# A change to a kernel

A Trainium2 kernel in raw Bass. Each change is traced through the code before it is run; then its result is given, and at the end why.

## The reference

~~~python
import numpy as np
import jax
import jax.numpy as jnp
def _softmax(x, axis=-1):
    return jax.nn.softmax(x, axis=axis)
def _gelu(x):
    return jax.nn.gelu(x, approximate=True)
def _silu(x):
    return jax.nn.silu(x)
def _sigmoid(x):
    return jax.nn.sigmoid(x)
def _layernorm(x, axis=-1, eps=1e-5):
    m = jnp.mean(x, axis=axis, keepdims=True)
    v = jnp.var(x, axis=axis, keepdims=True)
    return (x - m) / jnp.sqrt(v + eps)
def _scatter_add(tgt, idx, src, axis=0):
    return tgt.at[idx].add(src)
def _segment_sum(src, seg, n):
    return jax.ops.segment_sum(src, seg, n)
kernel_name = 'mk_conv_seq_d1_conv_nchw512_dae8b6'
def setup_inputs(seed: int = 0):
    np.random.seed(seed)
    _w = jnp.asarray
    def _rec_inputs():
        import jax
        import jax.numpy as jnp
        _gk = jax.random.key(seed)
        x = 7.22e-05 + 1 * jax.random.normal(jax.random.fold_in(_gk, 1), (16, 512, 32, 32), jnp.float32)
        return x
    x = _rec_inputs()
    def _L0_conv_setup():
        import jax, jax.numpy as jnp
        import numpy as np
        N_HEADS = 8
        key = jax.random.key(seed)
        k1, k2, k3 = jax.random.split(key, 3)
        B, C, H, W = (16, 512, 32, 32)
        x = jax.random.normal(k1, (B, C, H, W), dtype=jnp.float32)
        w_qkv = jax.random.normal(k2, (C, 3 * C), dtype=jnp.float32) * C ** (-0.5)
        b_qkv = jnp.zeros((3 * C,), dtype=jnp.float32)
        w_proj = jax.random.normal(k3, (C, C), dtype=jnp.float32) * C ** (-0.5)
        b_proj = jnp.zeros((C,), dtype=jnp.float32)
        return {'x': x, 'w_qkv': w_qkv, 'b_qkv': b_qkv, 'w_proj': w_proj, 'b_proj': b_proj}
    _L0_conv_all = _L0_conv_setup()
    _L0_conv_in = {k: v for k, v in _L0_conv_all.items() if k in ('w_qkv', 'b_qkv', 'w_proj', 'b_proj', )}
    del _L0_conv_all
    return {
        "x": x,
        "L0_conv_w_qkv": _L0_conv_in["w_qkv"],
        "L0_conv_b_qkv": _L0_conv_in["b_qkv"],
        "L0_conv_w_proj": _L0_conv_in["w_proj"],
        "L0_conv_b_proj": _L0_conv_in["b_proj"],
    }
def reference(x, L0_conv_w_qkv, L0_conv_b_qkv, L0_conv_w_proj, L0_conv_b_proj):
    import jax
    import jax.numpy as jnp
    def _L0_conv_ref(x, w_qkv, b_qkv, w_proj, b_proj):
        import jax, jax.numpy as jnp
        import numpy as np
        N_HEADS = 8
        B, C, H, W = x.shape
        S = H * W
        d_k = C // N_HEADS
        scale = d_k ** (-0.5)
        xr = x.reshape(B, C, S).transpose(0, 2, 1)
        qkv = (xr @ w_qkv + b_qkv).reshape(B, S, N_HEADS, 3 * d_k)
        q, k, v = jnp.split(qkv, 3, axis=-1)
        attn = jnp.einsum('bihd,bjhd->bijh', q, k) * scale
        attn = jax.nn.softmax(attn, axis=2)
        out = jnp.einsum('bijh,bjhd->bihd', attn, v).reshape(B, S, N_HEADS * d_k)
        out = out @ w_proj + b_proj
        out = out.transpose(0, 2, 1).reshape(B, C, H, W)
        return out + x
    def _gn(v, G=32, eps=1e-5):
        B_, C_, H_, W_ = v.shape
        g = v.reshape(B_, G, C_ // G, H_, W_)
        m = jnp.mean(g, axis=(2, 3, 4), keepdims=True)
        s = jnp.var(g, axis=(2, 3, 4), keepdims=True)
        return ((g - m) / jnp.sqrt(s + eps)).reshape(v.shape)
    def _ln_c(v, eps=1e-6):
        m = jnp.mean(v, axis=1, keepdims=True)
        s = jnp.var(v, axis=1, keepdims=True)
        return (v - m) / jnp.sqrt(s + eps)
    def _ln_t(v, eps=1e-5):
        m = jnp.mean(v, axis=-1, keepdims=True)
        s = jnp.var(v, axis=-1, keepdims=True)
        return (v - m) / jnp.sqrt(s + eps)
    def _to_tokens(v):
        B_, C_, H_, W_ = v.shape
        return v.reshape(B_, C_, H_ * W_).transpose(0, 2, 1)
    def _from_tokens(t, like):
        B_, C_, H_, W_ = like.shape
        return t.transpose(0, 2, 1).reshape(B_, C_, H_, W_)
    x = _L0_conv_ref(x, L0_conv_w_qkv, L0_conv_b_qkv, L0_conv_w_proj, L0_conv_b_proj)
    return x
_drawn_inputs = setup_inputs
def setup_inputs(seed=0):
    import zlib
    import numpy as np
    out = dict(_drawn_inputs(seed))
    spreads = {'L0_conv_b_qkv': (0.0, 0.1), 'L0_conv_b_proj': (0.0, 0.1)}
    factors = {}
    for name, (base, spread) in spreads.items():
        noise = np.random.default_rng([zlib.crc32(name.encode()), seed]).standard_normal(out[name].shape)
        drawn = base * np.exp(spread * noise) if base else spread * noise
        out[name] = jnp.asarray(drawn.astype(out[name].dtype))
    for name, factor in factors.items():
        out[name] = (out[name] * factor).astype(out[name].dtype)
    return out
~~~

## The kernel

This version passes the check below. Lines that stand in the diff are not repeated here, as marked.

~~~python
import concourse.bass as bass
from concourse import mybir
from contextlib import ExitStack
def attention_kernel(nc, x, w_qkv, b_qkv, w_proj, b_proj, ident, out):
    f32, f32r = mybir.dt.float32, mybir.dt.float32r
    ACT = mybir.ActivationFunctionType
    ALU = mybir.AluOpType
    AXX = mybir.AxisListType.X
    P = 128
    BATCH, C, S = x.shape
    HEADS = 8
    D = C // HEADS
    SCALE = float(D) ** -0.5
    KT = C // P
    NH = 2
    HALF = S // NH
    PAIRS = HEADS // 2
    IT = S // P
    UNITS = HEADS * IT
    QT = IT // NH
    QUARTER = 2 * P
    PVS = UNITS // 2
# ... lines 23 to 51 stand in the diff
    def tile_of(t, b, g):
        n, m = g // KT, g % KT
        return t[b, m * P:(m + 1) * P, n * HALF:(n + 1) * HALF]
    ctx = ExitStack()
    with ctx:
        def sb(name, shape, dt=f32):
            return ctx.enter_context(nc.sbuf_tensor(name, shape, dt))
        def sem(name):
            return ctx.enter_context(nc.semaphore(name))
        wqk = [sb(f"wqk_{s}", [P, KT, HEADS, P], f32r) for s in "hl"]
        wv = [sb(f"wv_{s}", [P, KT, HEADS, D], f32r) for s in "hl"]
        wp = [sb(f"wp_{s}", [P, KT, C], f32r) for s in "hl"]
        xs = [sb(f"x_{s}", [P, KT, S], f32r) for s in "hl"]
        q_hl = [sb(f"q_hl{i}", [P, S], f32r) for i in range(2)]
        k_hh = [sb(f"k_hh{i}", [P, S], f32r) for i in range(2)]
        k_ll = [sb(f"k_ll{i}", [P, S], f32r) for i in range(2)]
        v_hl = [sb(f"v_hl{i}", [P, IT, 2, P], f32r) for i in range(2)]
        pt = [sb(f"pt_{s}", [P, 2, IT, QUARTER], f32r) for s in "hl"]
# ... lines 70 to 76 stand in the diff
        idm = sb("idm", [P, P])
        bqk = sb("bqk", [P, HEADS])
        bv = sb("bv", [P, PAIRS])
        bp = sb("bp", [P, KT])
        negmax = sb("negmax", [P, 2])
        sums = sb("sums", [P, 2])
        rinv = sb("rinv", [P, 2])
# ... lines 84 to 89 stand in the diff
        w_loaded = [sem(f"w_loaded{i}") for i in range(2)]
        w_high = sem("w_high")
        w_low = sem("w_low")
        b_scaled = sem("b_scaled")
        ring_loaded = [sem(f"ring_loaded{i}") for i in range(RING)]
        x_high = sem("x_high")
        x_low = sem("x_low")
# ... lines 97 to 103 stand in the diff
        exp_done = sem("exp_done")
        recip_done = sem("recip_done")
        norm_done = sem("norm_done")
        fill_done = sem("fill_done")
        fill_high = sem("fill_high")
        fill_low = sem("fill_low")
        pv_done = sem("pv_done")
        olow_done = sem("olow_done")
        o_done = sem("o_done")
        os_high = sem("os_high")
        os_low = sem("os_low")
        out_done = sem("out_done")
        stored = sem("stored")
# ... lines 117 to 131 stand in the diff
            sp.dma_start(w_stage[:, 0, 0:3 * C], w_qkv[0:P, :]).then_inc(w_loaded[0], 16)
            sp.dma_start(w_stage[:, 1, 0:3 * C], w_qkv[P:2 * P, :]).then_inc(w_loaded[1], 16)
            sp.dma_start(idm[:], ident).then_inc(const_loaded, 16)
            bq = b_qkv.rearrange("(h c) -> c h", c=3 * D)
            sp.dma_start(bqk[:], bq[0:P, :], allow_slow_non_contiguous=True).then_inc(const_loaded, 16)
            bvv = b_qkv.rearrange("(k a c) -> a c k", a=2, c=3 * D)
            for a in range(2):
                sp.dma_start(bv[a * D:(a + 1) * D, :], bvv[a, 2 * D:3 * D, :],
                             allow_slow_non_contiguous=True).then_inc(const_loaded, 16)
            sp.dma_start(bp[:], b_proj.rearrange("(m c) -> c m", c=P),
                         allow_slow_non_contiguous=True).then_inc(const_loaded, 16)
            for c in range(RING, X_CHUNKS):
                sp.wait_ge(x_low, c - RING + 1)
                sp.dma_start(ring[c % RING][:], x_chunk(0, c)).then_inc(ring_loaded[c % RING], 16)
            for k in range(2, KT):
                sp.wait_ge(w_low, 3 * (k - 1))
                sp.dma_start(w_stage[:, k % 2, 0:3 * C],
                             w_qkv[k * P:(k + 1) * P, :]).then_inc(w_loaded[k % 2], 16)
            for k in range(0, KT, 2):
                sp.wait_ge(w_low, 3 * KT if k else 3 * (KT - 1))
                sp.dma_start(w_stage[:, k // 2, 0:2 * C].rearrange("p (k n) -> p k n", k=2),
                             w_proj[k * P:(k + 2) * P, :].rearrange("(k p) n -> p k n", p=P)
# ... lines 154 to 175 stand in the diff
                    sp.wait_ge(x_low, X_CHUNKS * b + 2 * X_CHUNKS)
                else:
                    sp.wait_ge(stored, 16 * OUTS * b + 16)
                for g in range(RING):
                    i = (X_CHUNKS + g) % RING
# ... lines 181 to 187 stand in the diff
                    sp.wait_ge(out_done, OUTS * b + (g + 2))
                    sp.dma_start(tile_of(out, b, g), ring[i][:]).then_inc(stored, 16)
                    if g + RING < OUTS:
                        sp.wait_ge(stored, 16 * OUTS * b + 16 * (g + 2))
                        sp.dma_start(ring[i][:], tile_of(x, b, g + RING)).then_inc(ring_loaded[i], 16)
            with sp.Fori(0, BATCH - 1) as b:
                body(b, True)
            body(BATCH - 1, False)
# ... lines 196 to 220 stand in the diff
                for n in range(NH):
                    for e, kk in enumerate((k_hh, k_ll)):
                        last = nc.tensor.matmul(scores[u % 2][:, n * HALF:(n + 1) * HALF],
                                                q_hl[i][:, it * P:(it + 1) * P],
                                                kk[i][:, n * HALF:(n + 1) * HALF],
                                                start=e == 0, stop=e == 1)
                return last
            def turn(bank, blocks):
                for j, blk in enumerate(blocks):
                    last = nc.tensor.transpose(turned[bank][:, j, :], blk, idm[:])
                return last
            pe.wait_ge(w_low, 3 * KT)
            for i in range(4):
                pe.wait_ge(x_low, KT * (i % 2 + 1))
                if i > 0:
                    pe.wait_ge(qk_low, i)
                project_qk(ps_g, i // 2, i % 2).then_inc(group_done, 1)
            pe.wait_ge(const_loaded, 16 * 5)
            for n in range(NH):
                if n == 0:
                    pe.wait_ge(qk_low, QK0)
                else:
                    pe.wait_ge(vt_done, n)
                project_v(ps_g, 0, n).then_inc(group_done, 1)
# ... lines 245 to 251 stand in the diff
                fill, nqk, nv = FILLS0, QK0, V0
                last_g = "out"
                def g_free():
                    if last_g == "qk":
                        pe.wait_ge(qk_low, QKS * b + nqk)
                    elif last_g == "v":
                        pe.wait_ge(vt_done, VS * b + nv)
                    else:
                        pe.wait_ge(out_done, OUTS * b + 1)
                        pe.wait_ge(qk_low, QKS * b + nqk)
                        pe.wait_ge(vt_done, VS * b + nv)
                def attend(q, part, fills):
                    head, quarter = q // (IT // 2), q % (IT // 2)
                    cols = slice((quarter % 2) * QUARTER, (quarter % 2 + 1) * QUARTER)
                    if part == 0:
                        pe.wait_ge(fill_low, FILLS * b + fills)
                        if q == 0:
                            pe.wait_ge(out_done, OUTS * b + 1)
                        elif q % 2 == 0:
                            pe.wait_ge(o_done, 2 * HEADS * b + q // 2)
                    for jt in range(QT * part, QT * (part + 1)):
                        for e in range(2):
                            last = nc.tensor.matmul(ps_o[:, cols], v_hl[head // 2 % 2][:, jt, head % 2, :],
                                                    pt[e][:, q % 2, jt, :],
                                                    start=jt == 0 and e == 0, stop=jt == IT - 1 and e == 1)
                    if part:
                        last.then_inc(pv_done, 1)
                for h in range(HEADS):
                    for t in range(IT):
                        u = h * IT + t
                        before = fill
                        if more or u + 2 < UNITS:
# ... lines 284 to 310 stand in the diff
                                last_g = kind
                        if (h, t) in V_TURN and (more or not V_TURN[h, t][2]):
                            pe.wait_ge(fill_low, FILLS * b + (fill - 1))
                            pe.wait_ge(vt_done, VS * b + nv)
                            turn(fill % 2, [v_t[:, j * P:(j + 1) * P] for j in range(QT)]
                                 ).then_inc(fill_done, 1)
                            fill += 1
# ... lines 318 to 328 stand in the diff
                    n = g // KT
                    if g % KT == 0:
                        pe.wait_ge(os_low, 2 * KT * b + KT * (n + 1))
                    if g == 0:
# ... lines 333 to 339 stand in the diff
            with pe.Fori(0, BATCH - 1) as b:
                body(b, True)
            body(BATCH - 1, False)
        @block.scalar
        def _(act):
            def exponentials(u, unit):
# ... lines 346 to 354 stand in the diff
            def split_x(c, slot):
                k, n = c % KT, c // KT
                nc.scalar.activation(xs[0][:, k, n * HALF:(n + 1) * HALF], ring[slot][:],
                                     ACT.Copy).then_inc(x_high, 1)
            def v_high(pair, n, bank):
                nc.scalar.activation(v_hl[pair % 2][:, QT * n:QT * (n + 1), :, 0:D],
                                     turned[bank][:].rearrange("p j (a d) -> p j a d", a=2),
                                     ACT.Copy).then_inc(fill_high, 1)
            for c in range(RING):
                act.wait_ge(ring_loaded[c], 16)
                split_x(c, c)
            for k in range(KT):
                act.wait_ge(w_loaded[k % 2], 16 * (k // 2 + 1))
                for part, (dst, scale) in enumerate(((wqk[0][:, k, :, 0:D], SCALE), (wqk[0][:, k, :, D:P], 1.0),
                                                     (wv[0][:, k, :, :], 1.0))):
                    src = w_stage[:, k % 2, 0:3 * C].rearrange("p (h c) -> p h c", h=HEADS)
                    nc.scalar.activation(dst, src[:, :, part * D:(part + 1) * D], ACT.Copy,
                                         scale=scale).then_inc(w_high, 1)
                if k < 2:
                    for c in range(RING + 3 * k, min(RING + 3 * k + 3, X_CHUNKS)):
                        act.wait_ge(ring_loaded[c % RING], 16 * (c // RING + 1))
                        split_x(c, c % RING)
# ... lines 377 to 385 stand in the diff
                    act.wait_ge(fill_done, n)
                stage_v(0)
                if n == 0:
                    act.wait_ge(fill_done, 1)
                    v_high(0, 0, 0)
            for i in range(2):
                act.wait_ge(w_loaded[i], 16 * 3)
                nc.scalar.activation(wp[0][:, 2 * i:2 * i + 2, :],
                                     w_stage[:, i, 0:2 * C].rearrange("p (k n) -> p k n", k=2),
                                     ACT.Copy).then_inc(w_high, 1)
# ... lines 396 to 402 stand in the diff
                    if half_index:
                        act.wait_ge(o_done, 2 * HEADS * b + half_index)
                    nc.scalar.copy(o_low[:], ps_o[D:P, :]).then_inc(olow_done, 1)
                for h in range(HEADS):
                    for t in range(IT):
                        u = h * IT + t
                        for f in range(2):
                            act.wait_ge(fill_done, FILLS * b + (fill + 1))
                            if u == 0 and f == 0:
                                act.wait_ge(group_done, GROUPS * b + GROUPS0)
                            elif u % 2 == 0 and u >= 4 and f == 0:
                                act.wait_ge(pv_done, PVS * b + (u // 2 - 1))
                            col = (u % 2) * P
                            nc.scalar.activation(pt[0][:, u // 2 % 2, QT * f:QT * (f + 1), col:col + P],
                                                 turned[fill % 2][:],
                                                 ACT.Copy).then_inc(fill_high, 1)
# ... lines 419 to 434 stand in the diff
                        if (h, t) in V_TURN and (more or not V_TURN[h, t][2]):
                            act.wait_ge(fill_done, FILLS * b + (fill + 1))
                            v_high(V_TURN[h, t][0], V_TURN[h, t][1], fill % 2)
                            fill += 1
                        for c in X_SPLIT.get((h, t), ()) if more else ():
                            slot = c % RING
                            loads[slot] += 1
                            act.wait_ge(ring_loaded[slot], 16 * LOADS[slot] * b + 16 * loads[slot])
                            split_x(c, slot)
                lower_half_out(2 * HEADS - 1)
                for n in range(NH):
                    for k in range(KT):
# ... lines 447 to 455 stand in the diff
                                             ACT.Copy).then_inc(os_high, 1)
            with act.Fori(0, BATCH - 1) as b:
                body(b, True)
            body(BATCH - 1, False)
        @block.vector
        def _(dve):
            def maximum(u, unit):
                dve.wait_ge(scores_done, unit + 1)
                nc.vector.tensor_reduce(negmax[:, u % 2:u % 2 + 1], scores[u % 2][:], AXX, ALU.max,
                                        negate=True).then_inc(max_done, 1)
# ... lines 466 to 475 stand in the diff
                                        v[:, :, :, 0:D].bitcast(f32), ALU.subtract).then_inc(fill_low, 1)
            dve.wait_ge(const_loaded, 16 * 5)
            nc.vector.tensor_scalar(bqk[0:D, :], bqk[0:D, :], SCALE, None, ALU.mult).then_inc(b_scaled, 1)
            nc.vector.memset(rinv[:], 0.0).then_inc(out_done, 1)
            for k in range(KT):
                src = w_stage[:, k % 2, 0:3 * C].rearrange("p (h c) -> p h c", h=HEADS)
                for part, (hi, lo, scale) in enumerate(
                        ((wqk[0][:, k, :, 0:D], wqk[1][:, k, :, 0:D], SCALE),
                         (wqk[0][:, k, :, D:P], wqk[1][:, k, :, D:P], 1.0),
                         (wv[0][:, k, :, :], wv[1][:, k, :, :], 1.0))):
                    dve.wait_ge(w_high, 3 * k + part + 1)
                    nc.vector.scalar_tensor_tensor(out=lo, in0=src[:, :, part * D:(part + 1) * D], scalar=scale,
                                                   in1=hi.bitcast(f32), op0=ALU.mult,
                                                   op1=ALU.subtract).then_inc(w_low, 1)
# ... lines 490 to 496 stand in the diff
                dve.wait_ge(w_high, 3 * KT + i + 1)
                nc.vector.tensor_tensor(wp[1][:, 2 * i:2 * i + 2, :],
                                        w_stage[:, i, 0:2 * C].rearrange("p (k n) -> p k n", k=2),
                                        wp[0][:, 2 * i:2 * i + 2, :].bitcast(f32),
                                        ALU.subtract).then_inc(w_low, 1)
            for u in range(2):
                maximum(u, u)
            for u in range(2):
                reciprocal(u, u)
            def body(b, more):
                fill, nqk = FILLS0, QK0
                loads = list(LOADS0)
                def whole_out(half_index):
                    head, half = half_index // 2, half_index % 2
                    rows = slice((head % 2) * D, (head % 2 + 1) * D)
                    dve.wait_ge(olow_done, 2 * HEADS * b + (half_index + 1))
                    nc.vector.tensor_tensor(o[rows, head // 2, half * HALF:(half + 1) * HALF], ps_o[0:D, :],
                                            o_low[:], ALU.add).then_inc(o_done, 1)
                for h in range(HEADS):
                    for t in range(IT):
                        u = h * IT + t
                        ahead_unit = more or u + 2 < UNITS
                        if ahead_unit:
                            maximum(u, UNITS * b + (u + 2))
                        for f in range(2):
                            dve.wait_ge(fill_high, FILLS * b + (fill + 1))
                            part = (slice(None), u // 2 % 2, slice(QT * f, QT * (f + 1)),
                                    slice((u % 2) * P, (u % 2 + 1) * P))
                            nc.vector.tensor_tensor(pt[1][part], turned[fill % 2][:], pt[0][part].bitcast(f32),
                                                    ALU.subtract).then_inc(fill_low, 1)
# ... lines 527 to 539 stand in the diff
                            fill += 1
                        for c in X_SPLIT.get((h, t), ()) if more else ():
                            loads[c % RING] += 1
                whole_out(2 * HEADS - 1)
                for n in range(NH):
                    for k in range(KT):
# ... lines 546 to 552 stand in the diff
                            dve.wait_ge(o_done, 2 * HEADS * b + 2 * HEADS)
                        nc.vector.tensor_tensor(os_[1][:, k, n * HALF:(n + 1) * HALF], src,
                                                os_[0][:, k, n * HALF:(n + 1) * HALF].bitcast(f32),
                                                ALU.subtract).then_inc(os_low, 1)
                for g in range(OUTS):
                    slot = (X_CHUNKS + g) % RING
                    loads[slot] += 1
                    group = GROUPS0 + (GROUPS - OUTS) - (0 if more else 6) + g + 1
                    dve.wait_ge(group_done, GROUPS * b + group)
                    dve.wait_ge(ring_loaded[slot], 16 * LOADS[slot] * b + 16 * loads[slot])
                    nc.vector.scalar_tensor_tensor(out=ring[slot][:], in0=(ps_o if g % 2 == 0 else ps_g)[:],
                                                   scalar=bp[:, g % KT:g % KT + 1], in1=ring[slot][:],
                                                   op0=ALU.add, op1=ALU.add).then_inc(out_done, 1)
            with dve.Fori(0, BATCH - 1) as b:
                body(b, True)
            body(BATCH - 1, False)
        @block.gpsimd
        def _(pool):
            def split_x(c, slot):
                k, n = c % KT, c // KT
                cols = slice(n * HALF, (n + 1) * HALF)
                nc.gpsimd.tensor_tensor(xs[1][:, k, cols], ring[slot][:], xs[0][:, k, cols].bitcast(f32),
                                        ALU.subtract).then_inc(x_low, 1)
            def normalise(u, unit):
                pool.wait_ge(recip_done, unit + 1)
                nc.gpsimd.tensor_tensor(probs[u % 2][:], probs[u % 2][:],
                                        rinv[:, u % 2:u % 2 + 1].broadcast_to([P, S]),
                                        ALU.mult).then_inc(norm_done, 1)
            for c in range(X_CHUNKS):
                pool.wait_ge(x_high, c + 1)
                split_x(c, c % RING)
            for u in range(2):
                normalise(u, u)
            def body(b, more):
                for h in range(HEADS):
                    for t in range(IT):
                        u = h * IT + t
                        if more or u + 2 < UNITS:
                            normalise(u, UNITS * b + (u + 2))
                        for c in X_SPLIT.get((h, t), ()) if more else ():
                            pool.wait_ge(x_high, X_CHUNKS * b + (X_CHUNKS + c + 1))
                            split_x(c, c % RING)
            with pool.Fori(0, BATCH - 1) as b:
                body(b, True)
            body(BATCH - 1, False)
def kernel(x, L0_conv_w_qkv, L0_conv_b_qkv, L0_conv_w_proj, L0_conv_b_proj):
    import numpy as np
    import concourse.bacc as bacc
    from concourse.bass_utils import run_bass_kernel_spmd
    x = np.asarray(x)
    batch, channels, height, width = x.shape
    arrays = {
        "x_in": np.ascontiguousarray(x).reshape(batch, channels, height * width),
        "w_qkv_in": np.ascontiguousarray(L0_conv_w_qkv),
        "b_qkv_in": np.ascontiguousarray(L0_conv_b_qkv),
        "w_proj_in": np.ascontiguousarray(L0_conv_w_proj),
        "b_proj_in": np.ascontiguousarray(L0_conv_b_proj),
        "ident_in": np.eye(128, dtype=np.float32),
    }
    nc = bacc.Bacc("TRN2", target_bir_lowering=False, num_devices=1)
    ins = [nc.dram_tensor(n, a.shape, mybir.dt.from_np(a.dtype), kind="ExternalInput").ap()
           for n, a in arrays.items()]
    out = nc.dram_tensor("out", arrays["x_in"].shape, mybir.dt.float32, kind="ExternalOutput").ap()
    attention_kernel(nc, *ins, out)
    result = run_bass_kernel_spmd(nc, [arrays], core_ids=[0])
    return result.results[0]["out"].reshape(x.shape)
~~~

## The check

Each version is built for the chip and then run in the instruction-level simulator with its race detector on. The run must end, and the outputs must be finite and agree with the reference within bounds. A version can fail by a data race, a semaphore race, a deadlock, NaN or inf, wrong values, a read of memory that it has not written, or a refusal by the build. The simulator fills memory that was never written with NaN and refuses most reads of bytes that still belong to an earlier tile.

## Change 1, to the kernel above

~~~diff
--- before.py
+++ after.py
@@ -23,29 +23,32 @@
     PROJECT = {}
     for part in range(2):
         for h in range(1, 7):
-            PROJECT[h, part] = ("qk", h + 1, 0, False, part)
-            PROJECT[h, 2 + part] = ("qk", h + 1, 1, False, part)
+            PROJECT[h, part] = ("qk", h + 1, 0, False, part, 2)
+            PROJECT[h, 2 + part] = ("qk", h + 1, 1, False, part, 2)
+        PROJECT[7, part] = ("qk", 0, 0, True, part, 2)
+        PROJECT[7, 2 + part] = ("qk", 0, 1, True, part, 2)
+        PROJECT[7, 4 + part] = ("v", 0, 0, True, part, 2)
+        PROJECT[7, 6 + part] = ("v", 0, 1, True, part, 2)
+    for part in range(4):
         for h in range(6):
-            PROJECT[h, 4 + part] = ("v", h // 2 + 1, h % 2, False, part)
-        PROJECT[7, part] = ("qk", 0, 0, True, part)
-        PROJECT[7, 2 + part] = ("qk", 0, 1, True, part)
-        PROJECT[7, 4 + part] = ("v", 0, 0, True, part)
-        PROJECT[7, 6 + part] = ("v", 0, 1, True, part)
-    V_TURN = {(h, 7): (h // 2 + 1, h % 2, False) for h in range(6)}
-    V_TURN[7, 6] = (0, 0, True)
+            PROJECT[h, 4 + part] = ("v", h // 2 + 1, h % 2, False, part, 4)
+    V_TURN = {(h + 1, 0): (h // 2 + 1, h % 2, False) for h in range(6)}
+    V_TURN[7, 7] = (0, 0, True)
     V_TURN[0, 0] = (0, 1, False)
     X_CHUNKS = KT * NH
-    X_SPLIT = {(6, 4): (0, 1), (6, 5): (2, 3), (6, 6): (4,), (6, 7): (5,), (7, 0): (6,), (7, 1): (7,)}
-    NOTHING = ("", 0, 0, False, 0)
+    X_SPLIT = {(6, 4): (0, 1), (6, 5): (2,), (6, 6): (3, 4), (6, 7): (5,), (7, 0): (6,), (7, 1): (7,)}
+    X_LOAD = {(1, 3): range(5), (6, 3): range(5, X_CHUNKS)}
+    NOTHING = ("", 0, 0, False, 0, 1)
     GROUPS0, GROUPS = 6, 32
     QK0, QKS = 4, 2 * HEADS
     V0, VS = 2, 2 * PAIRS
     FILLS0, FILLS = 1, 2 * UNITS + VS
     OUTS = KT * NH
-    MOVED = 6 * 16
-    LOADS0 = [3, 3, 2]
-    LOADS = [6, 5, 5]
-    RING = 3
+    COPIED = 2 * 16
+    RING = 5
+    SLOT_OF = [i % RING for i in range(X_CHUNKS + OUTS)]
+    LOADS0 = [SLOT_OF[:X_CHUNKS].count(i) for i in range(RING)]
+    LOADS = [SLOT_OF.count(i) for i in range(RING)]
     def x_chunk(b, c):
         k, n = c % KT, c // KT
         return x[b, k * P:(k + 1) * P, n * HALF:(n + 1) * HALF]
@@ -70,7 +73,6 @@
         os_ = [t[:].rearrange("p i a b -> p (i a b)").rearrange("p (k s) -> p k s", k=KT) for t in pt]
         probs = [sb(f"probs{i}", [P, S]) for i in range(2)]
         o = sb("o", [P, PAIRS, S])
-        stage_qk = [sb(f"stage_qk_{s}", [P, HALF], f32r) for s in "hl"]
         v_t = sb("v_t", [P, HALF])
         o_low = sb("o_low", [D, HALF])
         ring = [sb(f"ring{i}", [P, HALF]) for i in range(RING)]
@@ -84,6 +86,7 @@
         w_stage = o[:].rearrange("p a b -> p (a b)").rearrange("p (i n) -> p i n", i=2)
         scores = [ctx.enter_context(nc.psum_tensor(f"scores{i}", [P, S], f32)) for i in range(2)]
         turned = [ctx.enter_context(nc.psum_tensor(f"turned{i}", [P, 4, P], f32)) for i in range(2)]
+        turned_flat = turned[(FILLS0 + FILLS) % 2][:].rearrange("p j c -> p (j c)")
         ps_o = ctx.enter_context(nc.psum_tensor("ps_o", [P, HALF], f32))
         ps_g = ctx.enter_context(nc.psum_tensor("ps_g", [P, HALF], f32))
         const_loaded = sem("const_loaded")
@@ -97,7 +100,7 @@
         group_done = sem("group_done")
         qk_high = sem("qk_high")
         qk_low = sem("qk_low")
-        qk_moved = sem("qk_moved")
+        qk_copied = sem("qk_copied")
         vt_done = sem("vt_done")
         scores_done = sem("scores_done")
         max_done = sem("max_done")
@@ -117,15 +120,12 @@
         block = ctx.enter_context(nc.Block())
         @block.sync
         def _(sp):
-            def move_qk(head, n, nqk):
+            def copy_k(head, n, nqk):
                 cols = slice(n * HALF, (n + 1) * HALF)
-                i = head % 2
                 sp.wait_ge(qk_low, nqk + 1)
-                hi, lo = (s[:].bitcast(f32) for s in stage_qk)
-                for dst, rows, src in ((q_hl[i], 0, hi[0:D]), (q_hl[i], D, lo[0:D]),
-                                       (k_hh[i], 0, hi[D:P]), (k_hh[i], D, hi[D:P]),
-                                       (k_ll[i], 0, lo[D:P]), (k_ll[i], D, lo[D:P])):
-                    sp.dma_start(dst[rows:rows + D, cols].bitcast(f32), src).then_inc(qk_moved, 16)
+                for kk in (k_hh[head % 2], k_ll[head % 2]):
+                    kk = kk[:, cols].bitcast(f32)
+                    sp.dma_start(kk[0:D], kk[D:P]).then_inc(qk_copied, 16)
             sp.sem_inc(stored, 16)
             for c in range(RING):
                 sp.dma_start(ring[c][:], x_chunk(0, c)).then_inc(ring_loaded[c], 16)
@@ -154,22 +154,23 @@
                              ).then_inc(w_loaded[k // 2], 16)
             for head in range(2):
                 for n in range(NH):
-                    move_qk(head, n, 2 * head + n)
+                    copy_k(head, n, 2 * head + n)
             def body(b, more):
                 nqk = QKS * b + QK0
                 step = 0
                 loads = list(LOADS0)
                 for h in range(HEADS):
                     for t in range(IT):
-                        kind, head, n, ahead, part = PROJECT.get((h, t), NOTHING)
-                        if kind == "qk" and part and (more or not ahead):
-                            move_qk(head, n, nqk + step)
+                        kind, head, n, ahead, part, parts = PROJECT.get((h, t), NOTHING)
+                        if kind == "qk" and part == parts - 1 and (more or not ahead):
+                            copy_k(head, n, nqk + step)
                             step += 1
-                        if more and (h, t) == (6, 3):
-                            sp.wait_ge(stored, 16 * OUTS * b + 16)
-                            for c in range(X_CHUNKS):
-                                free = X_CHUNKS * b + (X_CHUNKS + max(c - RING + 1, 0))
-                                sp.wait_ge(x_low, free)
+                        if more and (h, t) in X_LOAD:
+                            if (h, t) == (1, 3):
+                                sp.wait_ge(stored, 16 * OUTS * b + 16)
+                            for c in X_LOAD[h, t]:
+                                if c >= RING:
+                                    sp.wait_ge(x_low, X_CHUNKS * b + (X_CHUNKS + c - RING + 1))
                                 sp.dma_start(ring[c % RING][:], x_chunk(b + 1, c)
                                              ).then_inc(ring_loaded[c % RING], 16)
                 if more:
@@ -181,7 +182,7 @@
                     sp.dma_start(ring[i][:], tile_of(x, b, g)).then_inc(ring_loaded[i], 16)
                 if more:
                     for n in range(NH):
-                        move_qk(1, n, nqk + step)
+                        copy_k(1, n, nqk + step)
                         step += 1
                 for g in range(OUTS):
                     i = (X_CHUNKS + g) % RING
@@ -196,25 +197,24 @@
             sp.wait_ge(stored, 16 * OUTS * BATCH + 16)
         @block.tensor
         def _(pe):
-            def product(bank, w, w_col, r, r_col, part):
+            def product(bank, w, w_col, r, r_col, part, parts):
                 terms = [(k, i, j) for k in range(KT) for i, j in ((0, 0), (0, 1), (1, 0))]
-                half = len(terms) // 2
-                for e, (k, i, j) in enumerate(terms):
-                    if part is not None and e // half != part:
-                        continue
+                each = len(terms) // parts
+                for e in range(part * each, (part + 1) * each):
+                    k, i, j = terms[e]
                     last = nc.tensor.matmul(bank[:], w_col(w[i], k), r_col(r[j], k),
                                             start=e == 0, stop=e == len(terms) - 1)
                 return last
-            def project_qk(bank, head, n, part=None):
+            def project_qk(bank, head, n, part=0, parts=1):
                 return product(bank, wqk, lambda w, k: w[:, k, head, :],
-                               xs, lambda a, k: a[:, k, n * HALF:(n + 1) * HALF], part)
-            def project_v(bank, pair, n, part=None):
+                               xs, lambda a, k: a[:, k, n * HALF:(n + 1) * HALF], part, parts)
+            def project_v(bank, pair, n, part=0, parts=1):
                 return product(bank, wv, lambda w, k: w[:, k, 2 * pair:2 * pair + 2, :],
-                               xs, lambda a, k: a[:, k, n * HALF:(n + 1) * HALF], part)
+                               xs, lambda a, k: a[:, k, n * HALF:(n + 1) * HALF], part, parts)
             def project_out(bank, g):
                 n, m = g // KT, g % KT
                 return product(bank, wp, lambda w, k: w[:, k, m * P:(m + 1) * P],
-                               os_, lambda a, k: a[:, k, n * HALF:(n + 1) * HALF], None)
+                               os_, lambda a, k: a[:, k, n * HALF:(n + 1) * HALF], 0, 1)
             def score(u):
                 head, it = u // IT, u % IT
                 i = head % 2
@@ -245,7 +245,7 @@
                 if n == 0:
                     pe.wait_ge(vt_done, n + 1)
                     turn(0, [v_t[:, j * P:(j + 1) * P] for j in range(QT)]).then_inc(fill_done, 1)
-            pe.wait_ge(qk_moved, MOVED * QK0)
+            pe.wait_ge(qk_copied, COPIED * QK0)
             for u in range(2):
                 score(u).then_inc(scores_done, 1)
             def body(b, more):
@@ -284,27 +284,29 @@
                             nxt = (u + 2) % UNITS
                             pe.wait_ge(exp_done, UNITS * b + (u + 1))
                             if nxt % IT == 0:
-                                pe.wait_ge(qk_moved, MOVED * QKS * b + MOVED * nqk)
+                                pe.wait_ge(qk_copied, COPIED * QKS * b + COPIED * nqk)
                             score(nxt).then_inc(scores_done, 1)
                         pe.wait_ge(norm_done, UNITS * b + (u + 1))
                         for f in range(2):
+                            if u == 0:
+                                pe.wait_ge(qk_low, QKS * b + QK0)
                             pe.wait_ge(fill_low, FILLS * b + max(fill - 1, 1))
                             turn(fill % 2, [probs[u % 2][:, j * P:(j + 1) * P]
                                             for j in range(QT * f, QT * (f + 1))]).then_inc(fill_done, 1)
                             fill += 1
                         if u >= 2:
                             attend(u // 2 - 1, u % 2, before)
-                        kind, head, n, ahead, part = PROJECT.get((h, t), NOTHING)
+                        kind, head, n, ahead, part, parts = PROJECT.get((h, t), NOTHING)
                         if kind and (more or not ahead):
                             if part == 0:
                                 g_free()
                             if kind == "qk":
                                 if ahead and part == 0:
                                     pe.wait_ge(x_low, X_CHUNKS * b + (X_CHUNKS + KT * (n + 1)))
-                                last = project_qk(ps_g, head, n, part)
+                                last = project_qk(ps_g, head, n, part, parts)
                             else:
-                                last = project_v(ps_g, head, n, part)
-                            if part:
+                                last = project_v(ps_g, head, n, part, parts)
+                            if part == parts - 1:
                                 last.then_inc(group_done, 1)
                                 nqk += kind == "qk"
                                 nv += kind == "v"
@@ -318,11 +320,11 @@
                 for part in range(2):
                     attend(PVS - 1, part, fill)
                 if more:
-                    for n in range(NH):
-                        g_free()
-                        project_qk(ps_g, 1, n).then_inc(group_done, 1)
-                        nqk += 1
-                        last_g = "qk"
+                    g_free()
+                    project_qk(ps_g, 1, 0).then_inc(group_done, 1)
+                    project_qk(turned_flat, 1, 1).then_inc(group_done, 1)
+                    nqk += NH
+                    last_g = "qk"
                 if not more:
                     pe.wait_ge(w_low, 3 * KT + 2)
                 for g in range(OUTS):
@@ -333,7 +335,10 @@
                         pe.wait_ge(o_done, 2 * HEADS * b + 2 * HEADS)
                         pe.wait_ge(w_low, 3 * KT + 2)
                     elif g == 1:
-                        g_free()
+                        if more:
+                            pe.wait_ge(qk_low, QKS * b + (nqk - 1))
+                        else:
+                            g_free()
                     else:
                         pe.wait_ge(out_done, OUTS * b + g)
                     project_out(ps_o if g % 2 == 0 else ps_g, g).then_inc(group_done, 1)
@@ -346,9 +351,12 @@
                 act.wait_ge(max_done, unit + 1)
                 nc.scalar.activation(probs[u % 2][:], scores[u % 2][:], ACT.Exp, bias=negmax[:, u % 2:u % 2 + 1],
                                      scale=1.0, accum_out=sums[:, u % 2:u % 2 + 1]).then_inc(exp_done, 1)
-            def stage_high(head):
-                nc.scalar.activation(stage_qk[0][:], ps_g[:], ACT.Identity,
-                                     bias=bqk[:, head:head + 1], scale=1.0).then_inc(qk_high, 1)
+            def qk_high_part(head, n, bank):
+                cols = slice(n * HALF, (n + 1) * HALF)
+                for dst, rows in ((q_hl, slice(0, D)), (k_hh, slice(D, P))):
+                    last = nc.scalar.activation(dst[head % 2][rows, cols], bank[rows, :], ACT.Identity,
+                                                bias=bqk[rows, head:head + 1], scale=1.0)
+                last.then_inc(qk_high, 1)
             def stage_v(pair):
                 nc.scalar.activation(v_t[:], ps_g[:], ACT.Identity,
                                      bias=bv[:, pair:pair + 1], scale=1.0).then_inc(vt_done, 1)
@@ -377,9 +385,7 @@
             act.wait_ge(b_scaled, 1)
             for i in range(QK0):
                 act.wait_ge(group_done, i + 1)
-                if i > 0:
-                    act.wait_ge(qk_moved, MOVED * i)
-                stage_high(i // 2)
+                qk_high_part(i // 2, i % 2, ps_g)
             for n in range(NH):
                 act.wait_ge(group_done, QK0 + n + 1)
                 if n:
@@ -396,7 +402,7 @@
             for u in range(2):
                 exponentials(u, u)
             def body(b, more):
-                fill, group, nqk, nv = FILLS0, GROUPS0, QK0, V0
+                fill, group = FILLS0, GROUPS0
                 loads = list(LOADS0)
                 def lower_half_out(half_index):
                     act.wait_ge(pv_done, PVS * b + 2 * (half_index + 1))
@@ -419,16 +425,14 @@
                             fill += 1
                         if more or u + 2 < UNITS:
                             exponentials(u, UNITS * b + (u + 2))
-                        kind, head, n, ahead, part = PROJECT.get((h, t), NOTHING)
+                        kind, head, n, ahead, part, parts = PROJECT.get((h, t), NOTHING)
                         if u % 4 == 1 and u >= 5:
                             lower_half_out((u - 5) // 4)
-                        if kind and part and (more or not ahead):
+                        if kind and part == parts - 1 and (more or not ahead):
                             group += 1
                             act.wait_ge(group_done, GROUPS * b + group)
                             if kind == "qk":
-                                act.wait_ge(qk_moved, MOVED * QKS * b + MOVED * nqk)
-                                stage_high(head)
-                                nqk += 1
+                                qk_high_part(head, n, ps_g)
                             else:
                                 act.wait_ge(fill_done, FILLS * b + fill)
                                 stage_v(head)
@@ -447,9 +451,7 @@
                         if k == 2 and more:
                             group += 1
                             act.wait_ge(group_done, GROUPS * b + group)
-                            act.wait_ge(qk_moved, MOVED * QKS * b + MOVED * nqk)
-                            stage_high(1)
-                            nqk += 1
+                            qk_high_part(1, n, ps_g if n == 0 else turned_flat)
                         if k == KT - 1 and n == 0:
                             act.wait_ge(o_done, 2 * HEADS * b + 2 * HEADS)
                         nc.scalar.activation(os_[0][:, k, n * HALF:(n + 1) * HALF], o[:, k, n * HALF:(n + 1) * HALF],
@@ -466,10 +468,15 @@
             def reciprocal(u, unit):
                 dve.wait_ge(exp_done, unit + 1)
                 nc.vector.reciprocal(rinv[:, u % 2:u % 2 + 1], sums[:, u % 2:u % 2 + 1]).then_inc(recip_done, 1)
-            def stage_low(head):
-                nc.vector.scalar_tensor_tensor(out=stage_qk[1][:], in0=ps_g[:], scalar=bqk[:, head:head + 1],
-                                               in1=stage_qk[0][:].bitcast(f32), op0=ALU.add,
-                                               op1=ALU.subtract).then_inc(qk_low, 1)
+            def qk_low_part(head, n, bank):
+                i, cols = head % 2, slice(n * HALF, (n + 1) * HALF)
+                for dst, to, high, rows in ((q_hl[i], slice(D, P), q_hl[i], slice(0, D)),
+                                            (k_ll[i], slice(D, P), k_hh[i], slice(D, P))):
+                    last = nc.vector.scalar_tensor_tensor(out=dst[to, cols], in0=bank[rows, :],
+                                                          scalar=bqk[rows, head:head + 1],
+                                                          in1=high[rows, cols].bitcast(f32),
+                                                          op0=ALU.add, op1=ALU.subtract)
+                last.then_inc(qk_low, 1)
             def v_low(pair, n, bank):
                 v = v_hl[pair % 2][:, QT * n:QT * (n + 1), :, :]
                 nc.vector.tensor_tensor(v[:, :, :, D:P], turned[bank][:].rearrange("p j (a d) -> p j a d", a=2),
@@ -490,7 +497,7 @@
             dve.wait_ge(b_scaled, 1)
             for i in range(QK0):
                 dve.wait_ge(qk_high, i + 1)
-                stage_low(i // 2)
+                qk_low_part(i // 2, i % 2, ps_g)
             dve.wait_ge(fill_high, 1)
             v_low(0, 0, 0)
             for i in range(2):
@@ -527,13 +534,13 @@
                             fill += 1
                         if ahead_unit:
                             reciprocal(u, UNITS * b + (u + 2))
-                        kind, head, n, ahead, part = PROJECT.get((h, t), NOTHING)
+                        kind, head, n, ahead, part, parts = PROJECT.get((h, t), NOTHING)
                         if u % 4 == 1 and u >= 5:
                             whole_out((u - 5) // 4)
-                        if kind == "qk" and part and (more or not ahead):
+                        if kind == "qk" and part == parts - 1 and (more or not ahead):
                             nqk += 1
                             dve.wait_ge(qk_high, QKS * b + nqk)
-                            stage_low(head)
+                            qk_low_part(head, n, ps_g)
                         if (h, t) in V_TURN and (more or not V_TURN[h, t][2]):
                             dve.wait_ge(fill_high, FILLS * b + (fill + 1))
                             v_low(V_TURN[h, t][0], V_TURN[h, t][1], fill % 2)
@@ -546,7 +553,7 @@
                         if k == 2 and more:
                             nqk += 1
                             dve.wait_ge(qk_high, QKS * b + nqk)
-                            stage_low(1)
+                            qk_low_part(1, n, ps_g if n == 0 else turned_flat)
                         dve.wait_ge(os_high, 2 * KT * b + (KT * n + k + 1))
                         src = o[:, k, n * HALF:(n + 1) * HALF]
                         if k == KT - 1 and n == 0:
~~~

### Trace

1. Hunks in order.
- Schedule tables: PROJECT gains a `parts` field, v for h<6 is spread over (h,4..7), V_TURN moves to (h+1,0) and (7,7), X_SPLIT is retimed, X_LOAD is new, RING becomes 5, LOADS is computed.
- `stage_qk` goes; `turned_flat` is a view of turned[1]; `qk_moved` becomes `qk_copied`.
- SP: `copy_k` copies only rows D:P to 0:D of k_hh and k_ll; x loads are split between (1,3) and (6,3).
- PE: `product` by parts; waits on qk_copied; a qk_low wait at u==0; the head 1 tail uses ps_g and turned_flat; the g==1 wait changes.
- ACT and DVE: `qk_high_part` and `qk_low_part` write q_hl, k_hh and k_ll directly, two instructions each.

2. Space and banks. stage_qk frees 2 x 2048 bytes and two more ring tiles take 2 x 2048: net zero. PSUM is scores 4 banks, turned 2, ps_o 1, ps_g 1, unchanged; `turned_flat` is [P,512] fp32, one bank.

3. Ring arithmetic. SLOT_OF = i%5 over 16 gives LOADS = 4,3,3,3,3 and LOADS0 = 2,2,2,1,1. Out slots (8+g)%5 are 3,4,0,1,2,3,4,0, which completes those counts. In the preamble, ACT at k=0 takes chunks 5, 6, 7 and at k=1 the range is empty: eight splits.

4. Are ring slots free at (1,3)? For b=0, `stored >= 16` is met at once. But SP has already waited for `qk_low` 4, and PE waits for x_low 8 before group 2, so all eight preamble splits precede. For b>=1, stored 128b+16 means every earlier store has landed. At (6,3), chunk 7 needs x_low 8b+8+3, so chunk 2, split at (6,5). SP blocks there, but head 7's copies were issued earlier in the same step, so the score of unit 56 at (6,6) is not held up. No cycle.

5. Is xs overwritten too early? ACT at (6,3) waits for the group_done of head 7's n=1 before the split at (6,4); the pool follows x_high. The last v projection ends at (5,7). Matmuls complete in program order, so all readers are finished.

6. Direct q/k writes. For head h+1 the group ends at (h,1) and (h,3). The last score of head h-1 was issued at u=8h-3, earlier on PE, so `group_done` covers readers of q_hl[(h+1)%2]. ACT writes matching rows. DVE moves bank rows 0:64 to q_hl rows 64:128, a shift that `whole_out` already makes; in1 and the bias start on the same partition in each instruction, and only one input is PSUM. Only the second instruction of each pair increments. The Trainium skill's TensorE page gives these queues as strict FIFO, and a VectorE or ScalarE instruction streams through one pipeline, so the second one's completion is taken to cover the first; completion order for ACT is not stated outright, which leaves some doubt.

7. qk_copied. Each copy gives 32. PE waits 32*4 in the preamble. At u=62, nqk = 4+14 = 18 and SP has issued exactly 18 copies; the next ones need PE to run past that point. In the next batch u=6 waits for 32*(16(b+1)+4), again the full total. No partial sum can meet any of these waits. The DMA's reads of rows D:P therefore finish before the same tile's next write too, since PE passed the wait before that later group.

8. turned_flat. FILLS = 128+8 = 136, FILLS0 = 1, so the view is turned[1]. Body fills run 1..136; fill 135 is the last on bank 1. PE's `attend(PVS - 1, 0, fill)` waits for fill_low 136b+137, so bank 1 is drained. The next batch's u==0 turn waits for qk_low 16b+4, which includes both tail parts. For g==1, ps_g was read by tail part n=0 and `qk_low, QKS*b+(nqk-1)` covers it.

9. V_TURN for h<6. The v group ends at (h,7), ACT stages v_t there, and PE turns it at (h+1,0) with nv = 2+h+1; the projection at (h+1,0) is qk or, at head 6, also qk, so v_t is intact. Pair 1's second half is turned at (2,0), and head 2 attends from u=18 with `before` counting that fill. v_hl[0] is rewritten for pair 2 at u=24 after pair 0's last read at u=17. Closed.

10. V_TURN[7,7] = (0, 0, True). Which half does v_t hold then? PROJECT gives (7,4),(7,5) to v n=0 and (7,6),(7,7) to v n=1. PE at (7,7) first runs `project_v(ps_g, 0, 1, 1, 2)`, which increments group_done and makes nv = 2+6+2 = 10. Only then comes `pe.wait_ge(vt_done, VS * b + nv)`, that is 8b+10.
ACT at (7,7): its fill is 136 after the two probability fills, so `act.wait_ge(fill_done, FILLS * b + fill)` asks for 136b+136, met by fill 135. It then runs `stage_v(0)`, overwriting v_t with n=1 and bringing vt_done to 8b+10. PE now performs fill 136 from v_t.

11. Does anything turn n=0 between (7,5) and (7,7)? V_TURN has no (7,6) entry any more, and (7,5)'s staged n=0 tile is only guarded against fills already issued. So fill 136 transposes the n=1 half. `v_high(0, 0, 0)` and `v_low` write it into v_hl[0][:, 0:4]. The next batch's V_TURN[0,0] = (0, 1, False) waits for vt_done 8b'+2 and turns the same v_t into v_hl[0][:, 4:8]. Both halves then hold tokens 512..1023; tokens 0..511 are lost for heads 0 and 1. The old entry at (7,6) turned before the n=1 group ended, while nv was still 9.

12. Is this a race, NaN or hang instead? Overwrite and turn are ordered by vt_done; all data is written and finite; every wait above is reachable. Batch 0 takes its pair 0 from the preamble and is right. Batches 1 to 15 weight the first 512 keys' probabilities with the wrong v rows for two of eight heads, on every schedule. The residual x dilutes the error, but a kernel that carries high and low parts of each operand suggests far tighter bounds than a percent-scale error.

13. Weighing. The certain fault is the lost n=0 v tile, deterministic and finite. The lesser doubts (one increment per pair of ACT or DVE instructions, the turned[1] reuse) close or stay weak. The forecast is a completed run with outputs that differ from the reference from batch 1 on.

Verdict before the run: it gives wrong values (chance of passing: 4 in 100).

### Result

The version gave wrong values.

~~~text
output 0 (16, 512, 32, 32): relative error 2.738e-02 (under 2e-2 is asked for); farthest at (8, 34, 12, 11): -1.7181627750396729 for -1.4447999000549316
~~~

## Trying a fix

Steps 10 and 11 found it. The relative error 2.738e-02, farthest at (8, 34, 12, 11), lies in batch 8, among those fed by `V_TURN[7, 7]`. The n=0 turn must follow its `stage_v` and precede the n=1 one; (7, 6) supplies that without new waits.

~~~diff
--- before.py
+++ after.py
@@ -34,5 +34,5 @@
             PROJECT[h, 4 + part] = ("v", h // 2 + 1, h % 2, False, part, 4)
     V_TURN = {(h + 1, 0): (h // 2 + 1, h % 2, False) for h in range(6)}
-    V_TURN[7, 7] = (0, 0, True)
+    V_TURN[7, 6] = (0, 0, True)
     V_TURN[0, 0] = (0, 1, False)
     X_CHUNKS = KT * NH
~~~

At (7, 6) PE waits for vt_done 8b+9, so it turns n=0. At (7, 7) ACT waits for fill_done 136b+137, which includes that turn, before staging n=1. FILLS stays 136 and the final fill stays 137, so `turned_flat` keeps bank 1. V_hl[0] was last read for head 5. The main remaining risk is a smaller value fault in the direct q and k writes, hidden by the large error; it seems small. Chance of passing: 93 in 100.

The patched version passed the check.

The run confirms that the outputs agree within bounds; the patched version was not run on a chip. The patch cures the fault, because the n=0 turn now comes before the n=1 staging. It adds no wait. It gives up one part of the change, the move of this turn from (7, 6) to (7, 7); the moved turns for h<6 stay.

## Why change 1 failed

The deciding rule comes from the code: a single-buffered tile must be read before its next write. Before the change, the (7, 6) entry gave that order for `v_t`: PE turned with `nv` at 9, and the fill count in ACT's wait at (7, 7) included the turn. The program's own semaphores impose the wrong order in the failing version, so a chip would be harmed too.

The trace in hindsight. Steps 10 and 11 decided it. The ring, fill and copy counts recount correctly.

Step 12 is false in "suggests far tighter bounds than a percent-scale error": the bound is 2e-2, and the error exceeded it only narrowly.

Step 6 left ACT completion order partly open. The patched version keeps those lines and passed, which settles it for the simulator only. Step 8's reuse of turned[1] stands there too. No second fault showed.

To carry over. When a schedule table moves the reader of a single-buffered staging tile, run the trip in which its next writer falls due. Check that the writer's wait count includes that reader and that the reader's wait does not require the newer write.
